# Retuned interaction schedule: more quad units, a longer summation lag, an earlier gather timetable, and whole-round product additions split between DMA and Pool

A Trainium2 kernel in raw Bass, reviewed for correctness before it was run.

## The reference

~~~python
import numpy as np
import jax
import jax.numpy as jnp
def _softmax(x, axis=-1):
    return jax.nn.softmax(x, axis=axis)
def _gelu(x):
    return jax.nn.gelu(x, approximate=True)
def _silu(x):
    return jax.nn.silu(x)
def _sigmoid(x):
    return jax.nn.sigmoid(x)
def _layernorm(x, axis=-1, eps=1e-05):
    m = jnp.mean(x, axis=axis, keepdims=True)
    v = jnp.var(x, axis=axis, keepdims=True)
    return (x - m) / jnp.sqrt(v + eps)
def _scatter_add(tgt, idx, src, axis=0):
    return tgt.at[idx].add(src)
def _segment_sum(src, seg, n):
    return jax.ops.segment_sum(src, seg, n)
kernel_name = 'mk_dlrm_tower_d1_rec_r8_2623c5'
def setup_inputs(seed: int=0):
    np.random.seed(seed)
    _w = jnp.asarray
    def _rec_inputs():
        import jax
        import jax.numpy as jnp
        _tk = jax.random.key(seed)
        dense_ctx = jax.random.normal(jax.random.fold_in(_tk, 190), (512, 16), jnp.float32)
        ids = jnp.stack([jax.random.randint(jax.random.fold_in(_tk, 200 + f), (512,), 0, v, jnp.int32) for f, v in enumerate([125000, 12500, 1000, 1000, 1000, 125000, 1250, 12500, 1250, 12500, 12500, 125000, 1000, 12500, 1250, 12500, 1250, 1000, 1250, 1250, 1250, 1250, 1250, 1250, 1000, 1250, 12500, 1000, 1000, 1000, 1250, 1250, 1000, 1000, 1000, 1000, 1000, 1000, 1250, 1250])], axis=1)
        tbl_0 = 0.05 * jax.random.normal(jax.random.fold_in(_tk, 500 + 0), (125000, 64), jnp.float32)
        tbl_1 = 0.05 * jax.random.normal(jax.random.fold_in(_tk, 500 + 1), (12500, 64), jnp.float32)
        tbl_2 = 0.05 * jax.random.normal(jax.random.fold_in(_tk, 500 + 2), (1000, 64), jnp.float32)
        tbl_3 = 0.05 * jax.random.normal(jax.random.fold_in(_tk, 500 + 3), (1000, 64), jnp.float32)
        tbl_4 = 0.05 * jax.random.normal(jax.random.fold_in(_tk, 500 + 4), (1000, 64), jnp.float32)
        tbl_5 = 0.05 * jax.random.normal(jax.random.fold_in(_tk, 500 + 5), (125000, 64), jnp.float32)
        tbl_6 = 0.05 * jax.random.normal(jax.random.fold_in(_tk, 500 + 6), (1250, 64), jnp.float32)
        tbl_7 = 0.05 * jax.random.normal(jax.random.fold_in(_tk, 500 + 7), (12500, 64), jnp.float32)
        tbl_8 = 0.05 * jax.random.normal(jax.random.fold_in(_tk, 500 + 8), (1250, 64), jnp.float32)
        tbl_9 = 0.05 * jax.random.normal(jax.random.fold_in(_tk, 500 + 9), (12500, 64), jnp.float32)
        tbl_10 = 0.05 * jax.random.normal(jax.random.fold_in(_tk, 500 + 10), (12500, 64), jnp.float32)
        tbl_11 = 0.05 * jax.random.normal(jax.random.fold_in(_tk, 500 + 11), (125000, 64), jnp.float32)
        tbl_12 = 0.05 * jax.random.normal(jax.random.fold_in(_tk, 500 + 12), (1000, 64), jnp.float32)
        tbl_13 = 0.05 * jax.random.normal(jax.random.fold_in(_tk, 500 + 13), (12500, 64), jnp.float32)
        tbl_14 = 0.05 * jax.random.normal(jax.random.fold_in(_tk, 500 + 14), (1250, 64), jnp.float32)
        tbl_15 = 0.05 * jax.random.normal(jax.random.fold_in(_tk, 500 + 15), (12500, 64), jnp.float32)
        tbl_16 = 0.05 * jax.random.normal(jax.random.fold_in(_tk, 500 + 16), (1250, 64), jnp.float32)
        tbl_17 = 0.05 * jax.random.normal(jax.random.fold_in(_tk, 500 + 17), (1000, 64), jnp.float32)
        tbl_18 = 0.05 * jax.random.normal(jax.random.fold_in(_tk, 500 + 18), (1250, 64), jnp.float32)
        tbl_19 = 0.05 * jax.random.normal(jax.random.fold_in(_tk, 500 + 19), (1250, 64), jnp.float32)
        tbl_20 = 0.05 * jax.random.normal(jax.random.fold_in(_tk, 500 + 20), (1250, 64), jnp.float32)
        tbl_21 = 0.05 * jax.random.normal(jax.random.fold_in(_tk, 500 + 21), (1250, 64), jnp.float32)
        tbl_22 = 0.05 * jax.random.normal(jax.random.fold_in(_tk, 500 + 22), (1250, 64), jnp.float32)
        tbl_23 = 0.05 * jax.random.normal(jax.random.fold_in(_tk, 500 + 23), (1250, 64), jnp.float32)
        tbl_24 = 0.05 * jax.random.normal(jax.random.fold_in(_tk, 500 + 24), (1000, 64), jnp.float32)
        tbl_25 = 0.05 * jax.random.normal(jax.random.fold_in(_tk, 500 + 25), (1250, 64), jnp.float32)
        tbl_26 = 0.05 * jax.random.normal(jax.random.fold_in(_tk, 500 + 26), (12500, 64), jnp.float32)
        tbl_27 = 0.05 * jax.random.normal(jax.random.fold_in(_tk, 500 + 27), (1000, 64), jnp.float32)
        tbl_28 = 0.05 * jax.random.normal(jax.random.fold_in(_tk, 500 + 28), (1000, 64), jnp.float32)
        tbl_29 = 0.05 * jax.random.normal(jax.random.fold_in(_tk, 500 + 29), (1000, 64), jnp.float32)
        tbl_30 = 0.05 * jax.random.normal(jax.random.fold_in(_tk, 500 + 30), (1250, 64), jnp.float32)
        tbl_31 = 0.05 * jax.random.normal(jax.random.fold_in(_tk, 500 + 31), (1250, 64), jnp.float32)
        tbl_32 = 0.05 * jax.random.normal(jax.random.fold_in(_tk, 500 + 32), (1000, 64), jnp.float32)
        tbl_33 = 0.05 * jax.random.normal(jax.random.fold_in(_tk, 500 + 33), (1000, 64), jnp.float32)
        tbl_34 = 0.05 * jax.random.normal(jax.random.fold_in(_tk, 500 + 34), (1000, 64), jnp.float32)
        tbl_35 = 0.05 * jax.random.normal(jax.random.fold_in(_tk, 500 + 35), (1000, 64), jnp.float32)
        tbl_36 = 0.05 * jax.random.normal(jax.random.fold_in(_tk, 500 + 36), (1000, 64), jnp.float32)
        tbl_37 = 0.05 * jax.random.normal(jax.random.fold_in(_tk, 500 + 37), (1000, 64), jnp.float32)
        tbl_38 = 0.05 * jax.random.normal(jax.random.fold_in(_tk, 500 + 38), (1250, 64), jnp.float32)
        tbl_39 = 0.05 * jax.random.normal(jax.random.fold_in(_tk, 500 + 39), (1250, 64), jnp.float32)
        _rk = jax.random.fold_in(_tk, 7)
        W_top1 = 0.0354441 * jax.random.normal(jax.random.fold_in(_tk, 801), (796, 512), jnp.float32)
        W_top2 = 0.0441942 * jax.random.normal(jax.random.fold_in(_tk, 802), (512, 256), jnp.float32)
        W_top3 = 0.0625 * jax.random.normal(jax.random.fold_in(_tk, 803), (256, 1), jnp.float32)
        b_top1 = jnp.zeros((512,), jnp.float32)
        b_top2 = jnp.zeros((256,), jnp.float32)
        return (dense_ctx, ids, tbl_0, tbl_1, tbl_2, tbl_3, tbl_4, tbl_5, tbl_6, tbl_7, tbl_8, tbl_9, tbl_10, tbl_11, tbl_12, tbl_13, tbl_14, tbl_15, tbl_16, tbl_17, tbl_18, tbl_19, tbl_20, tbl_21, tbl_22, tbl_23, tbl_24, tbl_25, tbl_26, tbl_27, tbl_28, tbl_29, tbl_30, tbl_31, tbl_32, tbl_33, tbl_34, tbl_35, tbl_36, tbl_37, tbl_38, tbl_39, W_top1, b_top1, W_top2, b_top2, W_top3)
    dense_ctx, ids, tbl_0, tbl_1, tbl_2, tbl_3, tbl_4, tbl_5, tbl_6, tbl_7, tbl_8, tbl_9, tbl_10, tbl_11, tbl_12, tbl_13, tbl_14, tbl_15, tbl_16, tbl_17, tbl_18, tbl_19, tbl_20, tbl_21, tbl_22, tbl_23, tbl_24, tbl_25, tbl_26, tbl_27, tbl_28, tbl_29, tbl_30, tbl_31, tbl_32, tbl_33, tbl_34, tbl_35, tbl_36, tbl_37, tbl_38, tbl_39, W_top1, b_top1, W_top2, b_top2, W_top3 = _rec_inputs()
    def _L0_rec_setup():
        import jax, jax.numpy as jnp
        import numpy as np
        def _pair_indices(num_fields):
            i_idx, j_idx = np.triu_indices(num_fields, k=1)
            return (jnp.asarray(i_idx), jnp.asarray(j_idx))
        key = jax.random.key(seed)
        k1, k2 = jax.random.split(key)
        B, F, D = (256, 40, 64)
        P = F * (F - 1) // 2
        x = jax.random.normal(k1, (B, F, D), dtype=jnp.float32)
        W = jax.random.normal(k2, (P, D, D), dtype=jnp.float32) * (1.0 / np.sqrt(D))
        return {'x': x, 'W': W}
    _L0_rec_all = _L0_rec_setup()
    _L0_rec_in = {k: v for k, v in _L0_rec_all.items() if k in ('W',)}
    del _L0_rec_all
    return {'dense_ctx': dense_ctx, 'ids': ids, 'tbl_0': tbl_0, 'tbl_1': tbl_1, 'tbl_2': tbl_2, 'tbl_3': tbl_3, 'tbl_4': tbl_4, 'tbl_5': tbl_5, 'tbl_6': tbl_6, 'tbl_7': tbl_7, 'tbl_8': tbl_8, 'tbl_9': tbl_9, 'tbl_10': tbl_10, 'tbl_11': tbl_11, 'tbl_12': tbl_12, 'tbl_13': tbl_13, 'tbl_14': tbl_14, 'tbl_15': tbl_15, 'tbl_16': tbl_16, 'tbl_17': tbl_17, 'tbl_18': tbl_18, 'tbl_19': tbl_19, 'tbl_20': tbl_20, 'tbl_21': tbl_21, 'tbl_22': tbl_22, 'tbl_23': tbl_23, 'tbl_24': tbl_24, 'tbl_25': tbl_25, 'tbl_26': tbl_26, 'tbl_27': tbl_27, 'tbl_28': tbl_28, 'tbl_29': tbl_29, 'tbl_30': tbl_30, 'tbl_31': tbl_31, 'tbl_32': tbl_32, 'tbl_33': tbl_33, 'tbl_34': tbl_34, 'tbl_35': tbl_35, 'tbl_36': tbl_36, 'tbl_37': tbl_37, 'tbl_38': tbl_38, 'tbl_39': tbl_39, 'W_top1': W_top1, 'b_top1': b_top1, 'W_top2': W_top2, 'b_top2': b_top2, 'W_top3': W_top3, 'L0_rec_W': _L0_rec_in['W']}
def reference(dense_ctx, ids, tbl_0, tbl_1, tbl_2, tbl_3, tbl_4, tbl_5, tbl_6, tbl_7, tbl_8, tbl_9, tbl_10, tbl_11, tbl_12, tbl_13, tbl_14, tbl_15, tbl_16, tbl_17, tbl_18, tbl_19, tbl_20, tbl_21, tbl_22, tbl_23, tbl_24, tbl_25, tbl_26, tbl_27, tbl_28, tbl_29, tbl_30, tbl_31, tbl_32, tbl_33, tbl_34, tbl_35, tbl_36, tbl_37, tbl_38, tbl_39, W_top1, b_top1, W_top2, b_top2, W_top3, L0_rec_W):
    import jax
    import jax.numpy as jnp
    def _L0_rec_ref(x, W):
        import jax, jax.numpy as jnp
        import numpy as np
        def _pair_indices(num_fields):
            i_idx, j_idx = np.triu_indices(num_fields, k=1)
            return (jnp.asarray(i_idx), jnp.asarray(j_idx))
        B, F, D = x.shape
        i_idx, j_idx = _pair_indices(F)
        vi = x[:, i_idx, :]
        vj = x[:, j_idx, :]
        viW = jnp.einsum('bpd,pde->bpe', vi, W)
        out = jnp.einsum('bpe,bpe->bp', viW, vj)
        return out
    e = jnp.stack([tbl_0[ids[:, 0]], tbl_1[ids[:, 1]], tbl_2[ids[:, 2]], tbl_3[ids[:, 3]], tbl_4[ids[:, 4]], tbl_5[ids[:, 5]], tbl_6[ids[:, 6]], tbl_7[ids[:, 7]], tbl_8[ids[:, 8]], tbl_9[ids[:, 9]], tbl_10[ids[:, 10]], tbl_11[ids[:, 11]], tbl_12[ids[:, 12]], tbl_13[ids[:, 13]], tbl_14[ids[:, 14]], tbl_15[ids[:, 15]], tbl_16[ids[:, 16]], tbl_17[ids[:, 17]], tbl_18[ids[:, 18]], tbl_19[ids[:, 19]], tbl_20[ids[:, 20]], tbl_21[ids[:, 21]], tbl_22[ids[:, 22]], tbl_23[ids[:, 23]], tbl_24[ids[:, 24]], tbl_25[ids[:, 25]], tbl_26[ids[:, 26]], tbl_27[ids[:, 27]], tbl_28[ids[:, 28]], tbl_29[ids[:, 29]], tbl_30[ids[:, 30]], tbl_31[ids[:, 31]], tbl_32[ids[:, 32]], tbl_33[ids[:, 33]], tbl_34[ids[:, 34]], tbl_35[ids[:, 35]], tbl_36[ids[:, 36]], tbl_37[ids[:, 37]], tbl_38[ids[:, 38]], tbl_39[ids[:, 39]]], axis=1)
    z = _L0_rec_ref(e, L0_rec_W)
    z = z.reshape(z.shape[0], -1)
    h = jnp.concatenate([z, dense_ctx], axis=1)
    h = jnp.maximum(h @ W_top1 + b_top1, 0.0)
    h = jnp.maximum(h @ W_top2 + b_top2, 0.0)
    y = h @ W_top3
    return y
_drawn_inputs = setup_inputs
def setup_inputs(seed=0):
    import zlib
    import numpy as np
    out = dict(_drawn_inputs(seed))
    spreads = {'b_top1': (0.0, 0.1), 'b_top2': (0.0, 0.1)}
    factors = {}
    for name, (base, spread) in spreads.items():
        noise = np.random.default_rng([zlib.crc32(name.encode()), seed]).standard_normal(out[name].shape)
        drawn = base * np.exp(spread * noise) if base else spread * noise
        out[name] = jnp.asarray(drawn.astype(out[name].dtype))
    for name, factor in factors.items():
        out[name] = (out[name] * factor).astype(out[name].dtype)
    return out
~~~

## The kernel before

This version passed the check below.

~~~python
from contextlib import ExitStack
import concourse.bass as bass
from concourse import mybir
F32 = mybir.dt.float32
I32 = mybir.dt.int32
I16 = mybir.dt.int16
BF16 = mybir.dt.bfloat16
ALU = mybir.AluOpType
ACT = mybir.ActivationFunctionType
ROWS = 128
BANK = 512
FIELDS = 40
DIM = 64
BATCH = 512
DENSE = 16
CHUNKS = BATCH // ROWS
UNITS = FIELDS // 2
QUAD = 32
ROUND = 4
DUO_SLOTS = 3
PROD_ROUNDS = 4
PROD_SLOTS = PROD_ROUNDS * ROUND
LAG = 2
GATHER_SLOTS = 6
W_SLOTS = 8
PAIRED = 14
QUADS = (UNITS - PAIRED) // 2
BLOCK_ROUNDS = QUAD // 4
GATHER_LEAD = 2
FOLD_LEAD = 6
FOLDED = range(9, 20)
INSIDE = 3
GATHERED_FIRST = 16
ROUND_GATHERS = [4] * 24
LATE_GATHERS = [1, 1, 2, 1, 1, 3, 1, 2, 1, 2, 1]
UNADDED = [29]
def pair_index(i, j):
    return i * FIELDS - i * (i + 1) // 2 + (j - i - 1)
HOT_FIELDS = [2, 3, 4, 12, 17, 24, 27, 28]
HOT_UNITS = len(HOT_FIELDS) // 2
LANES = 128
WARM_UP = 8
PARTS = 3
FIELD_ORDER = HOT_FIELDS + [f for f in range(FIELDS) if f not in HOT_FIELDS]
def fields_of(u):
    return FIELD_ORDER[2 * u], FIELD_ORDER[2 * u + 1]
class Plan:
    def __init__(self):
        pairs = []
        for u in range(PAIRED):
            pairs += [("pair", k, u) for k in range(u - u % 2)]
            if u % 4 == 3:
                pairs += self.mixed(u)
        full = len(pairs) // ROUND
        self.rounds = [pairs[i * ROUND:(i + 1) * ROUND] for i in range(full)]
        self.quad_start = []
        inside = pairs[full * ROUND:]
        for c in range(QUADS):
            u = PAIRED + 2 * c
            self.quad_start.append(len(self.rounds))
            if u % 4 == 2:
                inside += self.mixed(u + 1)
            if len(inside) == ROUND:
                self.rounds.append(inside)
                inside = []
            for k in range(0, u, 2):
                self.rounds.append([("low", k, c), ("low", k + 1, c), ("high", k, c), ("high", k + 1, c)])
        if inside:
            self.rounds.append(inside)
        assert all(len(r) == ROUND for r in self.rounds[:-1])
        self.duos = [d for r in self.rounds for d in r]
        self.blocks = -(-len(self.rounds) // BLOCK_ROUNDS)
        assert len(self.rounds) == BLOCK_ROUNDS * (self.blocks - 1) + 1 and ROUND * 4 + DENSE == QUAD
        self.gather_times()
        self.added = [r for r in range(self.quad_start[0], len(self.rounds)) if self.is_quad(r) and r not in UNADDED]
    def gather_times(self):
        parts = 2 * CHUNKS
        after = [0] * GATHERED_FIRST
        for r, count in enumerate(ROUND_GATHERS + LATE_GATHERS):
            after += [max(ROUND * r - 1, 1)] * count
        assert len(ROUND_GATHERS) == self.quad_start[0] + 1 and len(after) == parts * (UNITS - HOT_UNITS)
        self.gather_after = after
        for u in range(HOT_UNITS + GATHERED_FIRST // parts, UNITS):
            assert after[parts * (u + 1 - HOT_UNITS) - 1] + GATHER_LEAD <= self.transposed_at(u)
        for u in range(PAIRED, UNITS):
            assert self.transposed_at(u) // ROUND + 2 <= self.quad_start[(u - PAIRED) // 2]
    def mixed(self, u):
        return [(f"mix{n}", u - 3, u) for n in range(3)]
    def by_pe(self, u):
        return len([v for v in range(HOT_UNITS, u + 1) if v not in FOLDED])
    def is_quad(self, r):
        return self.rounds[r][0][0] == "low"
    def first_round(self, u):
        if u >= PAIRED:
            return self.quad_start[(u - PAIRED) // 2]
        return next(d for d, duo in enumerate(self.duos) if u in duo[1:]) // ROUND
    def transposed_at(self, u):
        if u <= HOT_UNITS:
            return 0
        if u >= FOLDED.start:
            gathered = self.gather_after[2 * CHUNKS * (u + 1 - HOT_UNITS) - 1] + FOLD_LEAD
            if u < FOLDED.start + INSIDE:
                return gathered
            return max(ROUND * -(-gathered // ROUND), self.transposed_at(u - 1) // ROUND * ROUND + ROUND)
        return next(d for d, duo in enumerate(self.duos) if u in duo[1:])
    def tile_pairs(self, d, half):
        kind, k, c = self.duos[d]
        if kind.startswith("mix"):
            row, columns = self.mixture(kind, k)[half]
            return tuple((fields_of(row)[half], fields_of(unit)[field], slice(0, DIM)) for unit, field in columns)
        i = fields_of(k)[half]
        if kind == "pair":
            return tuple((i, j, slice(0, DIM)) for j in fields_of(c))
        part = slice(0, DIM // 2) if kind == "low" else slice(DIM // 2, DIM)
        u = PAIRED + 2 * c
        return tuple((i, j, part) for j in fields_of(u) + fields_of(u + 1))
    def mixture(self, kind, k):
        m = k + 2
        return {
            "mix0": ((k, ((k + 1, 0), (k + 1, 1))), (m, ((m + 1, 0), (m + 1, 1)))),
            "mix1": ((m, ((m, 1), (m + 1, 1))), (k, ((k, 0), (k + 1, 0)))),
            "mix2": ((m + 1, ((m, 0), (m + 1, 1))), (k + 1, ((k, 1), (k + 1, 0)))),
        }[kind]
    def place(self, d, half):
        r, n = divmod(d, ROUND)
        row = 4 * (r % BLOCK_ROUNDS)
        if not self.is_quad(r):
            row += 2 * (n // 2)
        return r // BLOCK_ROUNDS, 2 * (n % 2) + half, row
def dlrm_tower(nc, ids, hot_ids, lane_rows, tables, w1_in, w2_in, head_in, dense_in, w_in, identity, selector, out):
    plan = Plan()
    NBLK = plan.blocks
    H1 = w1_in.shape[2]
    H2 = w2_in.shape[2]
    M1, M2 = H1 // ROWS, H2 // ROWS
    with ExitStack() as ctx:
        def sb(name, shape, dt=F32):
            return ctx.enter_context(nc.sbuf_tensor(name, shape, dt))
        def psum(name, shape):
            return ctx.enter_context(nc.psum_tensor(name, shape, F32))
        def sem(name):
            return ctx.enter_context(nc.semaphore(name))
        ids_sb = sb("ids_sb", [ROWS, CHUNKS, FIELDS], I32)
        ident = sb("ident", [ROWS, ROWS])
        select = sb("select", [ROWS, 2, 2 * QUAD])
        per_lane = lane_rows.shape[1]
        lane_rows_sb = sb("lane_rows_sb", [LANES, per_lane])
        gathered = sb("gathered", [ROWS, GATHER_SLOTS, CHUNKS, 2 * DIM])
        x = sb("x", [ROWS, UNITS, BATCH])
        x_mix = sb("x_mix", [ROWS, 4, BATCH])
        x_quad = sb("x_quad", [ROWS, 2 * QUADS, BATCH])
        x_fold = sb("x_fold", [ROWS, 2, CHUNKS, 2 * DIM])
        w = sb("w", [ROWS, W_SLOTS, ROUND, ROWS])
        prod = sb("prod", [ROWS, PROD_SLOTS, 2, BATCH])
        zT = sb("zT", [ROWS, NBLK, BATCH])
        last_z = sb("last_z", [ROWS, BATCH])
        zeros = last_z[:, :].bitcast(BF16)
        w1 = sb("w1", [ROWS, NBLK, H1])
        w2 = sb("w2", [ROWS, M1, H2])
        head = sb("head", [ROWS, M1 + M2 + M2 * QUAD])
        y_out = sb("y_out", [ROWS, BATCH // 4])
        hot = [prod[:, n // 2, n % 2, :].bitcast(BF16) for n in range(PROD_SLOTS)]
        hot += [x[:, u, :].bitcast(BF16) for u in range(HOT_UNITS, UNITS)]
        hot_tables = [prod[:, PROD_SLOTS - 1 - u, :, :] for u in range(HOT_UNITS)]
        hot_ids_sb = [prod[:, PROD_SLOTS - 1 - HOT_UNITS - u // 2, u % 2, :].bitcast(I16) for u in range(HOT_UNITS)]
        hot_rest = [x_quad[:, 2 * u:2 * u + 2, :] for u in range(QUADS)] + [zT[:, 0:2, :]]
        hot_last = [zT[:, 2 + u, :].bitcast(BF16) for u in range(HOT_UNITS)]
        assert HOT_UNITS * per_lane <= len(hot) and HOT_UNITS <= len(hot_rest) and 2 + HOT_UNITS < NBLK
        h1 = [prod[:, m // 2, m % 2, :] for m in range(M1)]
        h2 = [prod[:, M1 // 2 + m // 2, m % 2, :] for m in range(M2)]
        batch_halves = [slice(0, BATCH // 2), slice(BATCH // 2, BATCH)]
        b1, b2, w3 = head[:, 0:M1], head[:, M1:M1 + M2], head[:, M1 + M2:]
        y_ps = psum("y_ps", [ROWS, DUO_SLOTS, 2, BANK])
        z_ps = psum("z_ps", [ROWS, BANK])
        t_ps = psum("t_ps", [ROWS, BANK])
        hot_ps = [y_ps[:, 2, 0, :], y_ps[:, 2, 1, :], y_ps[:, 1, 0, :], t_ps[:, :]][4 - HOT_UNITS:]
        h1_ps = [t_ps[:, :], y_ps[:, 0, 0, :], y_ps[:, 0, 1, :], y_ps[:, 1, 0, :]]
        h2_ps = [[y_ps[:, 1, 1, :], y_ps[:, 2, 0, :]], h1_ps[0:2]]
        out_ps = y_ps[:, 2, 1, 0:BATCH // 4]
        first_ps = z_ps
        assert M1 == len(h1_ps) and M2 == len(h2_ps[0])
        ids_loaded = sem("ids_loaded")
        ident_loaded = sem("ident_loaded")
        select_loaded = sem("select_loaded")
        head_loaded = sem("head_loaded")
        w1_loaded = sem("w1_loaded")
        dense_loaded = sem("dense_loaded")
        first_half_loaded = sem("first_half_loaded")
        lane_rows_loaded = sem("lane_rows_loaded")
        hot_ids_loaded = [sem(f"hot_ids_loaded{u}") for u in range(HOT_UNITS)]
        hot_tables_loaded = [sem(f"hot_tables_loaded{u}") for u in range(HOT_UNITS)]
        zeros_ready = sem("zeros_ready")
        hot_ready = sem("hot_ready")
        rest_ready = sem("rest_ready")
        last_ready = sem("last_ready")
        hot_picked = sem("hot_picked")
        w_loaded = [sem(f"w_loaded{s}") for s in range(W_SLOTS)]
        unit_gathered = [sem(f"unit_gathered{s}") for s in range(GATHER_SLOTS)]
        unit_transposed = sem("unit_transposed")
        unit_folded = sem("unit_folded")
        x_ready = sem("x_ready")
        quad_ready = sem("quad_ready")
        mix_ready = sem("mix_ready")
        y_ready = sem("y_ready")
        prod_ready = sem("prod_ready")
        added = sem("added")
        accumulated = [sem(f"accumulated{n}") for n in range(PROD_ROUNDS)]
        summed = sem("summed")
        z_saved = sem("z_saved")
        last_copied = sem("last_copied")
        h1_summed = sem("h1_summed")
        h1_ready = sem("h1_ready")
        h2_summed = sem("h2_summed")
        h2_ready = sem("h2_ready")
        out_summed = sem("out_summed")
        out_ready = sem("out_ready")
        out_stored = sem("out_stored")
        block = ctx.enter_context(nc.Block())
        def upper(numbers):
            return numbers.bitcast(BF16)[:, :, 1::2]
        def copy_last(engine, m):
            for q in range(4):
                at = m * QUAD + ROUND * q
                engine.dma_start(zT[at:at + ROUND, NBLK - 1, :],
                                 last_z[q * QUAD:q * QUAD + ROUND, :]).then_inc(last_copied, 16)
        @block.sync
        def _(sp):
            for u in range(HOT_UNITS):
                sp.dma_start(hot_ids_sb[u],
                             hot_ids[u:u + 1, :].broadcast_to([LANES, 2 * BATCH])).then_inc(hot_ids_loaded[u], 16)
                if u == 0:
                    sp.wait_ge(hot_ids_loaded[0], 16)
            sp.dma_start(ident[:, :], identity).then_inc(ident_loaded, 16)
            for r in range(len(plan.rounds)):
                slot = r % W_SLOTS
                if r == 0:
                    sp.wait_ge(x_ready, 1)
                if r >= W_SLOTS:
                    sp.wait_ge(y_ready, ROUND * (r - W_SLOTS + 1))
                duos = len(plan.rounds[r])
                sp.dma_start(w[:, slot, 0:duos, :],
                             w_in[:, ROUND * r:ROUND * r + duos, :]).then_inc(w_loaded[slot], 16)
            sp.wait_ge(z_saved, NBLK)
            for m in range(M1 // 2):
                copy_last(sp, m)
            sp.wait_ge(out_ready, 1)
            sp.dma_start(out.rearrange("(q b) o -> q (b o)", q=4), y_out[0:ROWS:QUAD, :]).then_inc(out_stored, 16)
            sp.wait_ge(out_stored, 16)
        @block.gpsimd
        def _(pool):
            pool.wait_ge(ids_loaded, 16)
            def gather(g):
                u, part = divmod(g, 2 * CHUNKS)
                s, c = divmod(part, CHUNKS)
                f = fields_of(u)[s]
                slot = u % GATHER_SLOTS
                if part == 0 and u >= HOT_UNITS + GATHER_SLOTS:
                    pool.wait_ge(x_ready, u - GATHER_SLOTS + 1)
                if plan.gather_after[g - first]:
                    pool.wait_ge(prod_ready, plan.gather_after[g - first])
                nc.gpsimd.indirect_dma_start(
                    gathered[:, slot, c, s * DIM:(s + 1) * DIM], None, tables[f][:, :],
                    bass.IndirectOffsetOnAxis(ap=ids_sb[:, c, f:f + 1], axis=0),
                ).then_inc(unit_gathered[slot], 16)
            first = 2 * CHUNKS * HOT_UNITS
            done = 0
            def gather_up_to(products):
                start = done
                end = start
                while end < len(plan.gather_after) and plan.gather_after[end] < products:
                    gather(first + end)
                    end += 1
                return end
            for r in range(len(plan.rounds)):
                if r in plan.added:
                    done = gather_up_to(ROUND * r + ROUND - 1)
                    nth = plan.added.index(r)
                    low = ROUND * r % PROD_SLOTS
                    pool.wait_ge(prod_ready, ROUND * r + 3)
                    if nth >= PROD_ROUNDS:
                        pool.wait_ge(accumulated[nth % PROD_ROUNDS], 16 * (nth // PROD_ROUNDS))
                    nc.gpsimd.dma_start(prod[:, low, :, :], prod[:, low + 2, :, :],
                                        accum_op=ALU.add).then_inc(accumulated[nth % PROD_ROUNDS], 16)
                    done = gather_up_to(ROUND * r + ROUND)
                    pool.wait_ge(prod_ready, ROUND * r + 4)
                    nc.gpsimd.tensor_tensor(prod[:, low + 1, :, :], prod[:, low + 1, :, :], prod[:, low + 3, :, :],
                                            ALU.add).then_inc(added, 1)
                else:
                    done = gather_up_to(ROUND * r + ROUND)
        @block.scalar
        def _(act):
            act.dma_start(lane_rows_sb[:, :], lane_rows).then_inc(lane_rows_loaded, 16)
            act.dma_start(ids_sb[:, :, :], ids).then_inc(ids_loaded, 16)
            half = per_lane // 2 * DIM
            for s, f in enumerate(fields_of(0)):
                act.dma_start(hot_tables[0][:, s, :half], tables[f][:, :half]).then_inc(first_half_loaded, 16)
            for s, f in enumerate(fields_of(0)):
                act.dma_start(hot_tables[0][:, s, half:], tables[f][:, half:]).then_inc(hot_tables_loaded[0], 16)
            act.wait_ge(hot_ids_loaded[0], 16)
            for u in range(1, HOT_UNITS):
                for s, f in enumerate(fields_of(u)):
                    act.dma_start(hot_tables[u][:, s, :], tables[f]).then_inc(hot_tables_loaded[u], 16)
            act.dma_start(select[:, :, :], selector).then_inc(select_loaded, 16)
            act.dma_start(head[:, :], head_in).then_inc(head_loaded, 16)
            for m in range(M1):
                act.dma_start(zT[(m + 1) * QUAD - DENSE:(m + 1) * QUAD, NBLK - 1, :],
                              dense_in).then_inc(dense_loaded, 16)
            def save_x(u):
                if u < HOT_UNITS:
                    act.wait_ge(hot_picked, u + 1)
                    nc.scalar.copy(x[:, u, :], hot_ps[u]).then_inc(x_ready, 1)
                elif u not in FOLDED:
                    act.wait_ge(unit_transposed, plan.by_pe(u))
                    bank = first_ps if u == HOT_UNITS else t_ps
                    nc.scalar.copy(x[:, u, :], bank[:, :]).then_inc(x_ready, 1)
                else:
                    act.wait_ge(unit_folded, u - FOLDED.start + 1)
                    for e in range(ROWS // QUAD):
                        for b in range(ROWS // QUAD):
                            to = x[e * QUAD:(e + 1) * QUAD, u, :].rearrange("e (c b) -> e c b", c=CHUNKS)
                            last = nc.scalar.copy(to[:, :, b * QUAD:(b + 1) * QUAD],
                                                  x_fold[b * QUAD:(b + 1) * QUAD, u % 2, :, e * QUAD:(e + 1) * QUAD])
                    last.then_inc(x_ready, 1)
                if u >= PAIRED:
                    act.wait_ge(x_ready, u + 1)
                    for s in range(2):
                        for h in range(2):
                            n = 2 * (u % 2) + s
                            last = nc.scalar.copy(x_quad[n * QUAD:(n + 1) * QUAD, u - PAIRED - u % 2 + h, :],
                                                  x[s * DIM + h * QUAD:s * DIM + (h + 1) * QUAD, u, :])
                    last.then_inc(quad_ready, 1)
            def save_mixture(k):
                if k:
                    before = next(d for d, duo in enumerate(plan.duos) if duo[0] == "mix2" and duo[1] == k - 4)
                    act.wait_ge(prod_ready, before + 1)
                act.wait_ge(x_ready, k + 4)
                for n, kind in enumerate(("mix1", "mix2")):
                    for half, (_, columns) in enumerate(plan.mixture(kind, k)):
                        for side, (unit, field) in enumerate(columns):
                            copied = nc.scalar.copy(x_mix[side * DIM:(side + 1) * DIM, 2 * n + half, :],
                                                    x[field * DIM:(field + 1) * DIM, unit, :])
                copied.then_inc(mix_ready, 1)
            def save_z(b):
                act.wait_ge(summed, BLOCK_ROUNDS * (b + 1))
                nc.scalar.copy(zT[:, b, :], z_ps[:, :]).then_inc(z_saved, 1)
            for r in range(len(plan.rounds)):
                for d in range(ROUND * r, ROUND * r + len(plan.rounds[r])):
                    for u in range(UNITS):
                        if plan.transposed_at(u) == d:
                            save_x(u)
                            if u % 4 == 3:
                                save_mixture(u - 3)
                if r == 12:
                    act.dma_start(w1[:, :, :], w1_in).then_inc(w1_loaded, 16)
                    act.dma_start(w2[:, :, :], w2_in).then_inc(w1_loaded, 16)
                if (r - LAG) % BLOCK_ROUNDS == BLOCK_ROUNDS - 1 and r >= LAG:
                    save_z((r - LAG) // BLOCK_ROUNDS)
            if (len(plan.rounds) - LAG) // BLOCK_ROUNDS < NBLK - 1:
                save_z(NBLK - 2)
            act.wait_ge(summed, len(plan.rounds))
            nc.scalar.copy(last_z[:, :], z_ps[:, :]).then_inc(z_saved, 1)
            act.wait_ge(z_saved, NBLK)
            for m in range(M1 // 2, M1):
                copy_last(act, m)
            act.wait_ge(head_loaded, 16)
            for m in range(M1):
                act.wait_ge(h1_summed, m + 1)
                nc.scalar.activation(h1[m], h1_ps[m], ACT.Relu, bias=b1[:, m:m + 1]).then_inc(h1_ready, 1)
            for n, part in enumerate(batch_halves):
                for m in range(M2):
                    act.wait_ge(h2_summed, M2 * n + m + 1)
                    nc.scalar.activation(h2[m][:, part], h2_ps[n][m][:, part], ACT.Relu,
                                         bias=b2[:, m:m + 1]).then_inc(h2_ready, 1)
            act.wait_ge(out_summed, 2)
            nc.scalar.copy(y_out[:, :], out_ps).then_inc(out_ready, 1)
        @block.vector
        def _(dve):
            def one_hot(u, chunks):
                dve.wait_ge(hot_ids_loaded[u], 16)
                for q in chunks:
                    nc.vector.tensor_scalar(hot[per_lane * u + q], hot_ids_sb[u], lane_rows_sb[:, q:q + 1], None,
                                            ALU.is_equal).then_inc(hot_ready, 1)
            half = per_lane // 2
            def split_rest(u, columns):
                nc.vector.tensor_tensor(hot_rest[u][:, :, columns], hot_tables[u][:, :, columns],
                                        upper(hot_tables[u])[:, :, columns], ALU.subtract).then_inc(rest_ready, 1)
            def split_last(u, columns):
                nc.vector.tensor_tensor(hot_last[u].rearrange("p (s n) -> p s n", s=2)[:, :, columns],
                                        hot_rest[u][:, :, columns], upper(hot_rest[u])[:, :, columns],
                                        ALU.subtract).then_inc(last_ready, 1)
            nc.vector.memset(zeros[:, :], 0.0).then_inc(zeros_ready, 1)
            dve.wait_ge(lane_rows_loaded, 16)
            every = list(range(per_lane))
            lower_half, upper_half = slice(0, half * DIM), slice(half * DIM, per_lane * DIM)
            one_hot(0, every[:half])
            dve.wait_ge(first_half_loaded, 32)
            split_rest(0, lower_half)
            dve.wait_ge(hot_tables_loaded[0], 32)
            split_rest(0, upper_half)
            one_hot(0, every[half:])
            dve.wait_ge(rest_ready, 1)
            split_last(0, lower_half)
            dve.wait_ge(rest_ready, 2)
            split_last(0, upper_half)
            for u in range(1, HOT_UNITS):
                early = 3 if u == 1 else 0
                one_hot(u, every[:early])
                dve.wait_ge(hot_tables_loaded[u], 32)
                split_rest(u, slice(0, per_lane * DIM))
                one_hot(u, every[early:])
                dve.wait_ge(rest_ready, u + 2)
                split_last(u, slice(0, per_lane * DIM))
            def fold_unit(u):
                turn = (u - HOT_UNITS) // GATHER_SLOTS + 1
                dve.wait_ge(unit_gathered[u % GATHER_SLOTS], 16 * 2 * CHUNKS * turn)
                dve.wait_ge(x_ready, u - 1)
                nc.vector.transpose(x_fold[:, u % 2, :, :],
                                    gathered[:, u % GATHER_SLOTS, :, :]).then_inc(unit_folded, 1)
            have = {"x": 0, "quads": 0}
            for d, (kind, k, c) in enumerate(plan.duos):
                r = d // ROUND
                for u in FOLDED:
                    if plan.transposed_at(u) == d:
                        fold_unit(u)
                if kind in ("low", "high"):
                    if c >= have["quads"]:
                        have["quads"] = c + 1
                        dve.wait_ge(quad_ready, 2 * have["quads"])
                    n = 2 * c if kind == "low" else 2 * c + 1
                    factor = x_quad[:, n:n + 1, :].broadcast_to([ROWS, 2, BATCH])
                else:
                    if c >= have["x"]:
                        have["x"] = c + 1
                        dve.wait_ge(x_ready, have["x"])
                    if kind == "pair":
                        factor = x[:, c:c + 1, :].broadcast_to([ROWS, 2, BATCH])
                    elif kind == "mix0":
                        factor = x[:, k + 1:k + 4:2, :]
                    else:
                        dve.wait_ge(mix_ready, k // 4 + 1)
                        n = 0 if kind == "mix1" else 2
                        factor = x_mix[:, n:n + 2, :]
                dve.wait_ge(y_ready, d + 1)
                if d % ROUND == 0 and r >= PROD_ROUNDS:
                    dve.wait_ge(summed, r - PROD_ROUNDS + 1)
                nc.vector.tensor_tensor(prod[:, d % PROD_SLOTS, :, :], y_ps[:, d % DUO_SLOTS, :, :], factor,
                                        ALU.mult).then_inc(prod_ready, 1)
        @block.tensor
        def _(pe):
            def pick_rows(u, q, part):
                for s in range(2):
                    if part == PARTS - 1:
                        at = s * per_lane * DIM + q * DIM
                        weights = hot_last[u][:, at:at + DIM]
                    else:
                        weights = upper((hot_tables[u], hot_rest[u])[part])[:, s, q * DIM:(q + 1) * DIM]
                    last = nc.tensor.matmul(hot_ps[u][s * DIM:(s + 1) * DIM, :], weights,
                                            hot[per_lane * u + q][:, s * BATCH:(s + 1) * BATCH],
                                            start=q == 0 and part == 0,
                                            stop=q == per_lane - 1 and part == PARTS - 1)
                return last
            def warm_up():
                pe.wait_ge(zeros_ready, 1)
                for _ in range(WARM_UP):
                    nc.tensor.matmul(y_ps[:, 0, 0, :], zeros[:, 0:ROWS], zeros[:, 0:BANK], start=True, stop=True)
            def pick_first():
                half = per_lane // 2
                pe.wait_ge(first_half_loaded, 32)
                for q in range(half):
                    pe.wait_ge(hot_ready, q + 1)
                    pick_rows(0, q, 0)
                pe.wait_ge(rest_ready, 1)
                for q in range(half):
                    pick_rows(0, q, 1)
                pe.wait_ge(hot_tables_loaded[0], 32)
                pe.wait_ge(rest_ready, 2)
                for q in range(half, per_lane):
                    pe.wait_ge(hot_ready, q + 1)
                    pick_rows(0, q, 0)
                    pick_rows(0, q, 1)
                pe.wait_ge(last_ready, 1)
                for q in range(half):
                    pick_rows(0, q, 2)
                pe.wait_ge(last_ready, 2)
                for q in range(half, per_lane):
                    last = pick_rows(0, q, 2)
                last.then_inc(hot_picked, 1)
            def pick_unit(u):
                early = 3 if u == 1 else 0
                pe.wait_ge(hot_tables_loaded[u], 32)
                for q in range(early):
                    pe.wait_ge(hot_ready, per_lane * u + q + 1)
                    pick_rows(u, q, 0)
                pe.wait_ge(rest_ready, u + 2)
                for q in range(per_lane):
                    if q >= early:
                        pe.wait_ge(hot_ready, per_lane * u + q + 1)
                        pick_rows(u, q, 0)
                    pick_rows(u, q, 1)
                if u == HOT_UNITS - 1:
                    transpose_unit(HOT_UNITS)
                pe.wait_ge(last_ready, u + 2)
                for q in range(per_lane):
                    last = pick_rows(u, q, 2)
                last.then_inc(hot_picked, 1)
            def transpose_unit(u):
                turn = (u - HOT_UNITS) // GATHER_SLOTS + 1
                if u == HOT_UNITS:
                    pe.wait_ge(ident_loaded, 16)
                pe.wait_ge(unit_gathered[u % GATHER_SLOTS], 16 * 2 * CHUNKS * turn)
                if u == HOT_UNITS:
                    bank = first_ps
                else:
                    bank = t_ps
                    pe.wait_ge(x_ready, u)
                for c in range(CHUNKS):
                    last = nc.tensor.transpose(bank[:, c * ROWS:(c + 1) * ROWS],
                                               gathered[:, u % GATHER_SLOTS, c, :], ident[:, :])
                last.then_inc(unit_transposed, 1)
            have = {"x": 0}
            def interact(d):
                kind, k, c = plan.duos[d]
                r = d // ROUND
                if d % ROUND == 0:
                    pe.wait_ge(w_loaded[r % W_SLOTS], 16 * (r // W_SLOTS + 1))
                units = [row for row, _ in plan.mixture(kind, k)] if kind.startswith("mix") else [k, k]
                need = max(units) + 1
                if d == 1:
                    need = max(need, HOT_UNITS - 1)
                if need > have["x"]:
                    pe.wait_ge(x_ready, need)
                    have["x"] = need
                if d >= DUO_SLOTS:
                    pe.wait_ge(prod_ready, d - DUO_SLOTS + 1)
                for half in range(2):
                    rows = slice(half * DIM, half * DIM + DIM)
                    last = nc.tensor.matmul(y_ps[:, d % DUO_SLOTS, half, :], w[rows, r % W_SLOTS, d % ROUND, :],
                                            x[rows, units[half], :], start=True, stop=True)
                last.then_inc(y_ready, 1)
            def sum_round(r):
                b, _, row = plan.place(ROUND * r, 0)
                quad = plan.is_quad(r)
                if row == 0 and b:
                    pe.wait_ge(z_saved, b)
                closes = row == QUAD - 4 or r == len(plan.rounds) - 1
                if r in plan.added:
                    nth = plan.added.index(r)
                    pe.wait_ge(added, nth + 1)
                    pe.wait_ge(accumulated[nth % PROD_ROUNDS], 16 * (nth // PROD_ROUNDS + 1))
                    duos = range(ROUND * r, ROUND * r + 2)
                else:
                    duos = range(ROUND * r, ROUND * r + len(plan.rounds[r]))
                    pe.wait_ge(prod_ready, duos[-1] + 1)
                for d in duos:
                    for half in range(2):
                        _, q, row = plan.place(d, half)
                        last = nc.tensor.matmul(z_ps[q * QUAD:(q + 1) * QUAD, :],
                                                select[:, 1 if quad else 0, QUAD - row:2 * QUAD - row],
                                                prod[:, d % PROD_SLOTS, half, :],
                                                start=(r % BLOCK_ROUNDS == 0 and d < ROUND * r + 2),
                                                stop=closes and d >= duos[-1] - 1)
                last.then_inc(summed, 1)
            def layer1(m, blocks, first=False, last=False):
                for b in blocks:
                    rows = slice(m * QUAD, (m + 1) * QUAD) if b == NBLK - 1 else slice(0, ROWS)
                    done = nc.tensor.matmul(h1_ps[m], w1[rows, b, m * ROWS:(m + 1) * ROWS], zT[rows, b, :],
                                            start=first and b == blocks[0], stop=last and b == blocks[-1])
                return done
            warm_up()
            for r in range(len(plan.rounds)):
                for d in range(ROUND * r, ROUND * r + len(plan.rounds[r])):
                    for u in range(UNITS):
                        if plan.transposed_at(u) == d:
                            if u == 0:
                                pick_first()
                            elif u < HOT_UNITS:
                                pick_unit(u)
                            elif u > HOT_UNITS and u not in FOLDED:
                                transpose_unit(u)
                    interact(d)
                if r == LAG:
                    pe.wait_ge(select_loaded, 16)
                if r >= LAG:
                    sum_round(r - LAG)
            pe.wait_ge(w1_loaded, 32)
            full = list(range(NBLK - 1))
            pe.wait_ge(z_saved, NBLK - 2)
            layer1(0, full[:-1], first=True)
            sum_round(len(plan.rounds) - LAG)
            pe.wait_ge(prod_ready, ROUND * (len(plan.rounds) - 1) + 1)
            layer1(1, full[:1], first=True)
            sum_round(len(plan.rounds) - 1)
            pe.wait_ge(z_saved, NBLK - 1)
            layer1(0, full[-1:])
            layer1(1, full[1:])
            for m in range(2, M1 - 1):
                layer1(m, full, first=True)
            pe.wait_ge(dense_loaded, 16 * M1)
            pe.wait_ge(last_copied, 16 * 4 * M1)
            for m in range(M1 - 1):
                layer1(m, [NBLK - 1], last=True).then_inc(h1_summed, 1)
            layer1(M1 - 1, [NBLK - 1], first=True)
            layer1(M1 - 1, full, last=True).then_inc(h1_summed, 1)
            def layer2(n, m):
                for k in range(M1):
                    if n == 0 and m == 0:
                        pe.wait_ge(h1_ready, k + 1)
                    last = nc.tensor.matmul(h2_ps[n][m][:, batch_halves[n]], w2[:, k, m * ROWS:(m + 1) * ROWS],
                                            h1[k][:, batch_halves[n]], start=(k == 0), stop=(k == M1 - 1))
                last.then_inc(h2_summed, 1)
            def layer3(n):
                for k in range(M2):
                    pe.wait_ge(h2_ready, M2 * n + k + 1)
                    for q in (2 * n, 2 * n + 1):
                        last = nc.tensor.matmul(out_ps[q * QUAD:(q + 1) * QUAD, :], w3[:, k * QUAD:(k + 1) * QUAD],
                                                h2[k][:, q * ROWS:(q + 1) * ROWS],
                                                start=(k == 0), stop=(k == M2 - 1))
                last.then_inc(out_summed, 1)
            layer2(0, 0)
            layer2(0, 1)
            layer2(1, 0)
            pe.wait_ge(head_loaded, 16)
            layer3(0)
            layer2(1, 1)
            layer3(1)
def kernel(**inputs):
    import numpy as np
    import concourse.bacc as bacc
    from concourse.bass_utils import run_bass_kernel_spmd
    plan = Plan()
    identity = np.eye(ROWS, dtype=np.float32)
    selector = np.zeros((ROWS, 2, 2 * QUAD), np.float32)
    for e in range(ROWS):
        selector[e, 0, QUAD + e // DIM] = 1.0
        selector[e, 1, QUAD + e // QUAD] = 1.0
    W = np.asarray(inputs["L0_rec_W"])
    w_rows = np.zeros((ROWS, len(plan.duos), ROWS), np.float32)
    W_top1 = np.asarray(inputs["W_top1"])
    w1_rows = np.zeros((ROWS, plan.blocks, W_top1.shape[1]), np.float32)
    parts = [(m, slice(m * ROWS, (m + 1) * ROWS)) for m in range(W_top1.shape[1] // ROWS)]
    for d in range(len(plan.duos)):
        for half in range(2):
            b, q, row = plan.place(d, half)
            for side, pair in enumerate(plan.tile_pairs(d, half)):
                i, j, part = pair
                p = pair_index(min(i, j), max(i, j))
                n = part.stop - part.start
                w_rows[half * DIM:(half + 1) * DIM, d, side * n:(side + 1) * n] = (W[p] if i < j else W[p].T)[:, part]
                if b < plan.blocks - 1:
                    w1_rows[q * QUAD + row + side, b] = W_top1[p]
                else:
                    for m, columns in parts:
                        w1_rows[m * QUAD + ROUND * q + row + side, b, columns] = W_top1[p, columns]
    pairs = FIELDS * (FIELDS - 1) // 2
    for m, columns in parts:
        w1_rows[(m + 1) * QUAD - DENSE:(m + 1) * QUAD, plan.blocks - 1, columns] = W_top1[pairs:, columns]
    def by_rows(a):
        a = np.asarray(a)
        return a.reshape(-1, ROWS, a.shape[-1] if a.ndim > 1 else 1).transpose(1, 0, 2)
    w2_rows = by_rows(inputs["W_top2"])
    w3_rows = np.zeros((ROWS, w2_rows.shape[2] // ROWS, QUAD), np.float32)
    w3_rows[:, :, 0] = by_rows(inputs["W_top3"])[:, :, 0]
    head = np.concatenate([by_rows(inputs[n])[:, :, 0] for n in ("b_top1", "b_top2")]
                          + [w3_rows.reshape(ROWS, -1)], axis=1)
    nc = bacc.Bacc("TRN2", target_bir_lowering=False, num_devices=1)
    arrays = {}
    def given(name, array):
        array = np.ascontiguousarray(array)
        arrays[name] = array
        return nc.dram_tensor(name, array.shape, mybir.dt.from_np(array.dtype), kind="ExternalInput").ap()
    hot_rows = inputs[f"tbl_{HOT_FIELDS[0]}"].shape[0]
    per_lane = -(-hot_rows // LANES)
    lane_rows = np.arange(LANES * per_lane, dtype=np.float32).reshape(LANES, -1)
    hot_ids = np.ascontiguousarray(np.asarray(inputs["ids"])[:, HOT_FIELDS].T).view(np.int16)[:, ::2]
    hot_ids = hot_ids.reshape(HOT_UNITS, 2 * BATCH)
    assert LANES * per_lane < 2 ** 15
    def table(f):
        rows = np.asarray(inputs[f"tbl_{f}"])
        if f in HOT_FIELDS:
            rows = np.concatenate([rows, np.zeros((LANES * per_lane - len(rows), DIM), np.float32)])
            rows = rows.reshape(LANES, per_lane * DIM)
        return given(f"in_tbl_{f}", rows)
    tables = [table(f) for f in range(FIELDS)]
    ids = given("ids_rows", np.asarray(inputs["ids"]).reshape(CHUNKS, ROWS, FIELDS).transpose(1, 0, 2))
    out = nc.dram_tensor("out_0", (BATCH, 1), F32, kind="ExternalOutput").ap()
    dlrm_tower(nc, ids, given("hot_ids", hot_ids), given("lane_rows", lane_rows), tables, given("w1_rows", w1_rows), given("w2_rows", w2_rows), given("head_rows", head),
               given("dense_rows", np.asarray(inputs["dense_ctx"]).T), given("w_rows", w_rows),
               given("identity", identity), given("selector", selector), out)
    r = run_bass_kernel_spmd(nc, [arrays], core_ids=[0])
    return r.results[0]["out_0"]
~~~

## The change

The change moves units 12 and 13 from the paired layout to the quad layout, so more rounds can have their low and high products added before the selector matmuls. Each added round is now handled whole, either by one accumulating DMA or by one Pool `tensor_tensor`, in place of splitting every round between the two. `LAG` grows to 3 to give those additions more time. The gather timetable is redrawn so that embeddings arrive sooner for the earlier quad start.

~~~diff
--- before.py
+++ after.py
@@ -19,22 +19,23 @@
 ROUND = 4
 DUO_SLOTS = 3
 PROD_ROUNDS = 4
 PROD_SLOTS = PROD_ROUNDS * ROUND
-LAG = 2
+LAG = 3
 GATHER_SLOTS = 6
 W_SLOTS = 8
-PAIRED = 14
+PAIRED = 12
 QUADS = (UNITS - PAIRED) // 2
 BLOCK_ROUNDS = QUAD // 4
 GATHER_LEAD = 2
 FOLD_LEAD = 6
 FOLDED = range(9, 20)
 INSIDE = 3
-GATHERED_FIRST = 16
-ROUND_GATHERS = [4] * 24
-LATE_GATHERS = [1, 1, 2, 1, 1, 3, 1, 2, 1, 2, 1]
-UNADDED = [29]
+GATHERED_FIRST = 24
+ROUND_GATHERS = [4] * 17 + [3] * 7
+LATE_GATHERS = [2, 1, 2, 1, 2, 1, 2, 1, 1, 1, 1]
+ADDED_BY_DMA = [17, 19, 21, 24, 26, 28, 30, 32, 34, 36, 38, 40, 42, 44, 46]
+ADDED_BY_POOL = [25, 27, 29, 31, 33, 35, 37, 39, 41, 43, 45, 47]
 def pair_index(i, j):
     return i * FIELDS - i * (i + 1) // 2 + (j - i - 1)
 HOT_FIELDS = [2, 3, 4, 12, 17, 24, 27, 28]
 HOT_UNITS = len(HOT_FIELDS) // 2
@@ -71,15 +72,15 @@
         self.duos = [d for r in self.rounds for d in r]
         self.blocks = -(-len(self.rounds) // BLOCK_ROUNDS)
         assert len(self.rounds) == BLOCK_ROUNDS * (self.blocks - 1) + 1 and ROUND * 4 + DENSE == QUAD
         self.gather_times()
-        self.added = [r for r in range(self.quad_start[0], len(self.rounds)) if self.is_quad(r) and r not in UNADDED]
+        assert all(self.is_quad(r) for r in ADDED_BY_DMA + ADDED_BY_POOL)
     def gather_times(self):
         parts = 2 * CHUNKS
         after = [0] * GATHERED_FIRST
         for r, count in enumerate(ROUND_GATHERS + LATE_GATHERS):
             after += [max(ROUND * r - 1, 1)] * count
-        assert len(ROUND_GATHERS) == self.quad_start[0] + 1 and len(after) == parts * (UNITS - HOT_UNITS)
+        assert len(after) == parts * (UNITS - HOT_UNITS)
         self.gather_after = after
         for u in range(HOT_UNITS + GATHERED_FIRST // parts, UNITS):
             assert after[parts * (u + 1 - HOT_UNITS) - 1] + GATHER_LEAD <= self.transposed_at(u)
         for u in range(PAIRED, UNITS):
@@ -271,23 +272,20 @@
                     gather(first + end)
                     end += 1
                 return end
             for r in range(len(plan.rounds)):
-                if r in plan.added:
-                    done = gather_up_to(ROUND * r + ROUND - 1)
-                    nth = plan.added.index(r)
-                    low = ROUND * r % PROD_SLOTS
-                    pool.wait_ge(prod_ready, ROUND * r + 3)
+                done = gather_up_to(ROUND * r + ROUND)
+                low = ROUND * r % PROD_SLOTS
+                lows, highs = prod[:, low:low + 2, :, :], prod[:, low + 2:low + 4, :, :]
+                if r in ADDED_BY_DMA:
+                    nth = ADDED_BY_DMA.index(r)
+                    pool.wait_ge(prod_ready, ROUND * r + 4)
                     if nth >= PROD_ROUNDS:
                         pool.wait_ge(accumulated[nth % PROD_ROUNDS], 16 * (nth // PROD_ROUNDS))
-                    nc.gpsimd.dma_start(prod[:, low, :, :], prod[:, low + 2, :, :],
-                                        accum_op=ALU.add).then_inc(accumulated[nth % PROD_ROUNDS], 16)
-                    done = gather_up_to(ROUND * r + ROUND)
+                    nc.gpsimd.dma_start(lows, highs, accum_op=ALU.add).then_inc(accumulated[nth % PROD_ROUNDS], 16)
+                elif r in ADDED_BY_POOL:
                     pool.wait_ge(prod_ready, ROUND * r + 4)
-                    nc.gpsimd.tensor_tensor(prod[:, low + 1, :, :], prod[:, low + 1, :, :], prod[:, low + 3, :, :],
-                                            ALU.add).then_inc(added, 1)
-                else:
-                    done = gather_up_to(ROUND * r + ROUND)
+                    nc.gpsimd.tensor_tensor(lows, lows, highs, ALU.add).then_inc(added, 1)
         @block.scalar
         def _(act):
             act.dma_start(lane_rows_sb[:, :], lane_rows).then_inc(lane_rows_loaded, 16)
             act.dma_start(ids_sb[:, :, :], ids).then_inc(ids_loaded, 16)
@@ -542,13 +540,14 @@
                 quad = plan.is_quad(r)
                 if row == 0 and b:
                     pe.wait_ge(z_saved, b)
                 closes = row == QUAD - 4 or r == len(plan.rounds) - 1
-                if r in plan.added:
-                    nth = plan.added.index(r)
-                    pe.wait_ge(added, nth + 1)
+                duos = range(ROUND * r, ROUND * r + 2)
+                if r in ADDED_BY_DMA:
+                    nth = ADDED_BY_DMA.index(r)
                     pe.wait_ge(accumulated[nth % PROD_ROUNDS], 16 * (nth // PROD_ROUNDS + 1))
-                    duos = range(ROUND * r, ROUND * r + 2)
+                elif r in ADDED_BY_POOL:
+                    pe.wait_ge(added, ADDED_BY_POOL.index(r) + 1)
                 else:
                     duos = range(ROUND * r, ROUND * r + len(plan.rounds[r]))
                     pe.wait_ge(prod_ready, duos[-1] + 1)
                 for d in duos:
@@ -585,9 +584,10 @@
             pe.wait_ge(w1_loaded, 32)
             full = list(range(NBLK - 1))
             pe.wait_ge(z_saved, NBLK - 2)
             layer1(0, full[:-1], first=True)
-            sum_round(len(plan.rounds) - LAG)
+            for r in range(len(plan.rounds) - LAG, len(plan.rounds) - 1):
+                sum_round(r)
             pe.wait_ge(prod_ready, ROUND * (len(plan.rounds) - 1) + 1)
             layer1(1, full[:1], first=True)
             sum_round(len(plan.rounds) - 1)
             pe.wait_ge(z_saved, NBLK - 1)
~~~

## The check

The check is the build for the chip, then a run in the instruction-level simulator with its race detector on. The run must end, and the outputs must be finite and agree with the reference within bounds. The ways it can end:

A. it passes
B. a data race: two accesses to the same memory (SBUF, PSUM or DRAM) that nothing orders, a PSUM bank conflict among them
C. a semaphore race: a wait that different increments can meet, or an increment or clear that is not ordered with a wait and can change what the wait sees
D. deadlock or hang: instructions wait on each other for ever, whether the build finds the cycle, the simulator stops, or the run times out
E. NaN or inf turns up in an output or on the way
F. wrong values: finite, but they differ from the reference by more than the check allows
G. a read of memory that was never written or still holds another tile's data, or an access out of bounds
H. the build refuses the kernel: no space, an operand or instruction that the hardware rules do not allow, or a check of the builder such as low-precision accumulation
I. the chip stops the program with an error

## The review, before the run

**Plan.** With `PAIRED = 12` the paired list has 60 + 9 = 69 entries, giving 17 rounds and one left over, `("mix2", 8, 11)`. `quad_start` is [17, 23, 31, 39]. Round 23 is the leftover plus `mixed(15)`, and round 48 holds three duos. That makes 49 rounds and 7 blocks, so the block assertion holds. Every listed added round is a quad round. Quad rounds 18, 20 and 22 are summed unadded over four duos.

**Gather timetable.** The counts are 24 + 68 + 21 + 15 = 128, as asserted. The last gather of unit u has index 8(u-3)-1. The resulting `transposed_at` values are:
- units 5 to 8, by first use: 11, 15, 21, 30;
- units 9 to 11, by `gathered = ... + FOLD_LEAD`: 19+6 = 25, 27+6 = 33, 35+6 = 41;
- units 12 to 19: 52, 60, 68, 80, 88, 100, 120, 144.

All written assertions hold, but none requires these times to rise with u. Unit 9 is now at 25 and unit 8 at 30. With the old table, index 47 fell in round 7, so unit 9 was at 27+6 = 33, after unit 8.

**x_ready, the least trusted place.** It is a plain count, and every consumer reads `x_ready >= u + 1` as "units 0 to u are saved". ACT walks d in order:
- At d=25 it runs `save_x(9)`. `fold_unit(9)` needs only `x_ready` 8, so the fold proceeds and the count becomes 9 with unit 8 missing.
- At d=30 PE transposes unit 8 into `t_ps`. Only then can ACT copy it to `x[:, 8, :]`, raising the count to 10.
- At d=30 DVE meets `("pair", 0, 8)`. `dve.wait_ge(x_ready, have["x"])` waits for 9, which unit 9 already supplied. It then reads `x[:, c:c + 1, :]` with c=8.

The other DVE wait there, `y_ready >= 31`, proves that PE finished the transpose, not that ACT finished the copy. PE needs only unit 0 for that matmul, and none of its earlier waits exceeds `x_ready` 8. The next wait that covers the copy is `x_ready >= 10`, at d=38. The reads at d=30 to 37 are therefore unordered with ACT's write of `x[:, 8, :]`. That slot still holds one-hot data from the start, so an early read would give finite wrong products, not NaN.

**Other points checked.**
- `x_mix`: `save_mixture(12)` runs on ACT at d=80 and waits for `prod_ready` 93. Before product 92, DVE needs only `fold_unit(16)` at d=88 (`x_ready` 15, met). `save_z(1)` was done at r=18. This is a stall, not a deadlock.
- Product slots: round r waits for `summed >= r-3`. PE performs `sum_round(r-4)` at the end of iteration r-1, so `LAG = 3` fits four product rounds.
- Additions: DMA and Pool both wait for `prod_ready` 4r+4. PE waits for the matching `accumulated` multiple of 16 or `added` count. Slot reuse follows `summed`.
- Tail: the loop sums through round 45, then 46 and 47, then 48. `z_saved` 5 and 6 are reachable, and `y_ps` slot 0 is free after `prod_ready` 193.
- `hot_rest` now uses all four `x_quad` pairs. ACT overwrites them only after `hot_picked` 4.
- `gathered` slot 2: unit 14's gather waits for `x_ready` 9, which is weakened too. Its `prod_ready` 55 wait lies beyond d=38 and covers the reuse.
- SBUF: about 201,144 bytes per partition, below the roughly 208 KiB the Trainium skill's "SBUF — State Buffer" page gives as usable.
- The accumulating DMA moves 2048 elements per partition, and shapes match on both sides.
- Fp32 numerics are essentially unchanged.

Chances: A 5%, B 86%, C 2%, D 2%, E 0.5%, F 3%, G 0.5%, H 1%, I 0%.

Forecast: B.

## The result

The version failed with a data race.

~~~text
RaceCondition: Single-core race (core 0)
READ(x) without proper synchronization with prior op WRITE(x) which is Activation instruction #59, but this READ is only synchronized with Activation instructions through #58.
Prior Instruction I-801 : ACT TensorCopy wait:S[unit_transposed]>=5 out=[dt.float32@x_set+4096:[[10240, 128], [1, 512]]] in=[dt.float32@t_ps_set:[[512, 128], [1, 512]]]  update:S[x_ready]++1
Current Instruction I-1229 : DVE TensorTensor wait:S[y_ready]>=31 out=[dt.float32@prod_set+14336:[[16384, 128], [1, 1024]]] in=[dt.float32@y_ps_set:[[3072, 128], [1, 1024]], dt.float32@x_set+4096:[[10240, 128], [0, 2], [1, 512]]] op=AluOpType.mult  update:S[prod_ready]++1
~~~

## The repair

A later version passed the same check. Against the failing version:

~~~diff
--- before.py
+++ after.py
@@ -101,7 +101,7 @@
         if u >= FOLDED.start:
             gathered = self.gather_after[2 * CHUNKS * (u + 1 - HOT_UNITS) - 1] + FOLD_LEAD
             if u < FOLDED.start + INSIDE:
-                return gathered
+                return max(gathered, self.transposed_at(u - 1) + 1)
             return max(ROUND * -(-gathered // ROUND), self.transposed_at(u - 1) // ROUND * ROUND + ROUND)
         return next(d for d, duo in enumerate(self.duos) if u in duo[1:])
     def tile_pairs(self, d, half):
~~~

## Why

**The fault.** `x_ready` is one counter that ACT raises once per unit, in the order in which it runs `save_x`. DVE reads it as a statement about a particular unit: `have["x"] = c + 1`, then `dve.wait_ge(x_ready, have["x"])`. That is sound only while ACT saves the units in rising order. The order comes from `transposed_at`, which ACT, PE and DVE all follow.

**How the order broke.** Unit 8 is not folded, so it is placed at its first use. The paired list puts ("pair", 0, 8) at d=30: units 2 and 3 take d=0 to 3, the first mixture 4 to 6, unit 4 takes 7 to 10, unit 5 takes 11 to 14, unit 6 takes 15 to 20, unit 7 takes 21 to 26, and the second mixture 27 to 29.

Unit 9 is the first folded unit and is placed by `gathered = self.gather_after[...] + FOLD_LEAD`, at index 47.
- Before: 16 early gathers, then four per round, put index 47 in round 7, at 27 + 6 = 33.
- After: `GATHERED_FIRST = 24` puts it in round 5, at 19 + 6 = 25.

The branch `if u < FOLDED.start + INSIDE: return gathered` had no tie to the preceding unit. The branch below it, for units 12 and up, has one.

**Order of events.** At d=25 ACT runs `save_x(9)` and raises `x_ready` to 9. At d=30 PE transposes unit 8, and ACT's copy of it would raise the count to 10. DVE at d=30 waits for 9, which unit 9 has already given, and for `y_ready` 31, which comes from PE and not from ACT. It then reads `x[:, 8, :]` unordered with the copy.

**The message.** Both operands start at `x_set+4096`, which is 8 × 512, unit 8. The write waits for `unit_transposed` 5, which is `by_pe(8)` (units 4 to 8). The read waits for `y_ready` 31 and writes product slot 14 (14336 / 1024), so it is d=30.

The ACT numbers fit as well, if DMA starts and copies are counted. There are 18 DMA starts, five copies for units 0 to 4, eight for the first mixture, three for units 5 to 7, eight for the second mixture and sixteen for unit 9, making 58. Number 59 is unit 8's copy. DVE is ordered only through the last copy of unit 9.

**The repair.** Its only line is `return max(gathered, self.transposed_at(u - 1) + 1)`. Unit 9 becomes max(25, 31) = 31. Units 10 and 11 stay at 33 and 41. ACT now saves unit 8 at d=30 and unit 9 at d=31, so the ninth increment is unit 8's and the unchanged DVE wait means what it says. This cures the order rather than silencing the check, and the version passed. It needed no change to `LAG`, `PAIRED`, the gather table or the split of additions.

**Not settled.** The tool reports one pair. By the code, the reads at d=31 to 37 had the same gap, because the next wait that covers the copy is `x_ready` 10 at d=38. Whether an early read would have changed the output values was not run.

## On a chip

Yes, it could do harm: DVE and ACT are independent engines, and nothing makes DVE wait for the copy before d=38, so it could multiply by all or part of the old one-hot data in that slot and give finite wrong sums. This rests on the code and on the Trainium skill's "Trainium Architecture — The Big Picture", which calls unsynchronised concurrent access to one memory a real hazard. How often the timing would expose it is not shown.

## The review in hindsight

The review was right, and its argument names the same pair of accesses as the tool: ACT's write and DVE's read of `x[:, 8, :]` at d=30.

The deciding step was to compute `transposed_at` for every unit in place of relying on the plan's assertions. That put unit 9 at 25 beside unit 8 at 30. The review then asked what the ninth increment of `x_ready` stood for, and found that "unit 9 already supplied" it.

It also closed two ways in which another wait might have ordered the copy. `y_ready` 31 comes from PE's transpose and matmul, and PE had waited for no higher count than 8. Comparing with the old table (unit 9 at 33) showed why the earlier version did not have this fault. No real flaw in that argument shows.

## What to carry to other kernels

When the events of several items raise one counter and consumers read a partial count as "items 0 to n are done", the events must come in item order. After any change to a timetable, recompute the issue position of every item and check that it rises, above all where two placement rules meet. Assertions that each item is early enough for its own use do not show this: here moving one unit earlier broke the wait for another. A wait on a different engine's semaphore proves the work that raised it and what that engine had itself waited for before it; about a third engine it proves nothing more.
